# A change to a kernel

A Trainium2 kernel in raw Bass. Each change is traced through the code before it is run; then its result is given, and at the end why.

## The inputs

From the reference program:

~~~python
kernel_name = 'mk_perceiver_d2_seqx_r2_0c2e60'
~~~

The reference program's inputs, by name, type and shape:

~~~text
x: float32 [4, 128, 512]
ctx_1024: float32 [4, 2048, 512]
L0_xattn_Wq: float32 [512, 512]
L0_xattn_bq: float32 [512]
L0_xattn_Wk: float32 [512, 512]
L0_xattn_bk: float32 [512]
L0_xattn_Wv: float32 [512, 512]
L0_xattn_bv: float32 [512]
L0_xattn_Wo: float32 [512, 512]
L0_xattn_bo: float32 [512]
L0_attn_W_in: float32 [2320, 512]
L0_attn_conv_w: float32 [1280, 4]
L0_attn_conv_b: float32 [1280]
L0_attn_dt_bias: float32 [16]
L0_attn_A_log: float32 [16]
L0_attn_D_param: float32 [16]
L0_attn_norm_w: float32 [1024]
L0_attn_W_out: float32 [512, 1024]
L0_ffn_gate_w: float32 [8, 512]
L0_ffn_gate_b: float32 [8]
L0_ffn_expert_bias: float32 [8]
L0_ffn_w1: float32 [8, 512, 2048]
L0_ffn_b1: float32 [8, 2048]
L0_ffn_w2: float32 [8, 2048, 512]
L0_ffn_b2: float32 [8, 512]
L1_xattn_w_q: float32 [512, 512]
L1_xattn_b_q: float32 [512]
L1_xattn_w_kv: float32 [512, 1024]
L1_xattn_b_kv: float32 [1024]
L1_xattn_w_out: float32 [512, 512]
L1_xattn_b_out: float32 [512]
L1_attn_Wq: float32 [512, 512]
L1_attn_bq: float32 [512]
L1_attn_Wk: float32 [512, 512]
L1_attn_bk: float32 [512]
L1_attn_Wv: float32 [512, 512]
L1_attn_bv: float32 [512]
L1_attn_Wo: float32 [512, 512]
L1_attn_bo: float32 [512]
L1_ffn_gate_w: float32 [8, 512]
L1_ffn_w_gate: float32 [8, 256, 512]
L1_ffn_w_up: float32 [8, 256, 512]
L1_ffn_w_down: float32 [8, 512, 256]
~~~

## The kernel

This version passes the check below. Parts that the changes do not touch are left out, as marked.

~~~python
from contextlib import ExitStack
import math
import concourse.bass as bass
from concourse import mybir
F32 = mybir.dt.float32
ALU = mybir.AluOpType
ACT = mybir.ActivationFunctionType
AX = mybir.AxisListType
P = 128
B = 4
T = B * P
D = 512
KD = D // P
Z = 2048
ZB = 512
NZB = Z // ZB
ZC = Z // P
H = 16
DK = D // H
G = H // 4
DI = 1024
# ... lines 22 to 25 left out
E = 8
# ... lines 27 to 32 left out
COL = {}
_n = 0
for _name, _w in (("bq0", 4), ("bk0", 4), ("bq1", 4), ("bk1", 4), ("bv1x", 4), ("bq2", 4), ("bk2", 4),
                  ("conv_w", CB * TAPS), ("conv_b", CB), ("b1", E * FF // P),
                  ("gate0", KD * E), ("gate1", KD * E)):
    COL[_name] = (_n, _n + _w)
    _n += _w
# ... lines 40 to 46 stand in the diff
    _n += _w
NROW = _n
class Tiles:
    def __init__(self, sems, plan, banks=8):
        self.ready, self.read = sems[0], {"act": sems[1], "dve": sems[2]}
        self.banks = banks
        self.number, self.reader, self.count = {}, {}, {}
# ... lines 54 to 60 left out
    def bank(self, key):
        return self.number[key] % self.banks
# ... lines 63 to 67 left out
    def wait_ready(self, eng, key):
        eng.wait_ge(self.ready, self.number[key] + 1)
    def wait_read(self, eng, key):
        eng.wait_ge(self.read[self.reader[key]], self.count[key])
    def signal(self, key):
        return self.read[self.reader[key]]
def build(nc, a, out):
    ctx = ExitStack()
    with ctx:
        def sb(name, shape):
# ... lines 78 to 88 stand in the diff
        causal = sb("causal", [P, 4, P])
        ones8 = sb("ones8", [E, P])
        ramp8 = sb("ramp8", [P, E])
        stats = sb("stats", [P, B, 6])
        mv = sb("mv", [P, B, 2])
        small = sb("small", [P, 8, B])
        gat = sb("gat", [P, 6, B * E])
# ... lines 96 to 111 stand in the diff
            v = arena[0:dt_p, at * 512:at * 512 + n]
            if len(shape) == 2:
                v = v.rearrange("p (a b) -> p a b", a=shape[0])
# ... lines 115 to 134 stand in the diff
        sig = part(56, 4, D)
        dtx = part(0, B, DI)
        xD = part(9, B, DI)
        seg = part(27, 4, 4 * P)
        decay = part(31, 4, 4 * P)
        GT = part(35, B, P)
# ... lines 141 to 147 stand in the diff
        hT = [part(8 * NW + 4 * n, 4, T) for n in range(2)]
        b2 = part(8 * NW + 8, D, dt_p=E)
        onehotT = part(8 * NW + 9, T, dt_p=E)
# ... lines 151 to 168 left out
        ps = ctx.enter_context(nc.psum_tensor("ps", [P, 8, 512], F32))
        def col(name, i=0):
            return cols[:, COL[name][0] + i:COL[name][0] + i + 1]
        def row(name):
            return rows[:, ROW[name][0]:ROW[name][1]]
        consts_made = sem("consts_made")
        consts_loaded = sem("consts_loaded")
        x_loaded = sem("x_loaded")
        w0_loaded = sem("w0_loaded")
# ... lines 178 to 180 left out
        rstd_guess = [sem(f"rstd_guess{n}") for n in range(6)]
        xn_ready = [sem(f"xn_ready{n}") for n in range(6)]
# ... lines 183 to 205 stand in the diff
        conv_acc = sem("conv_acc")
        conv_ready = sem("conv_ready")
# ... lines 208 to 249 left out
        tiles1 = Tiles(s1, plan1)
# ... lines 251 to 265 left out
        tiles2 = Tiles(s2, plan2)
# ... lines 267 to 283 left out
        QSCALE = 1.0 / math.sqrt(DK)
# ... lines 285 to 287 left out
        def _(sp):
            def wait_in_loop(semaphore, value):
                sp.wait_ge(semaphore, value)
# ... lines 291 to 311 stand in the diff
            with sp.Fori(0, E) as e:
                for q in range(4):
# ... lines 314 to 318 left out
            sp.wait_ge(quarter_done, 4 * E + NW)
            sp.wait_ge(y_added, E + 1)
            sp.dma_start(ctx_head, a["ctx_head"]).then_inc(wDE_loaded, 16)
# ... lines 322 to 325 left out
            sp.wait_ge(tiles3.ready, tiles3.number[("o4", B - 1)] + 1)
# ... lines 327 to 332 left out
            sp.wait_ge(y_added, E + 1 + B)
            sp.dma_start(out.rearrange("b p d -> p b d"), X[:]).then_inc(stored, 16)
            sp.wait_ge(stored, 16)
        @block.gpsimd
        def _(pool):
            pool.memset(ident[:], 0.0).then_inc(consts_made, 1)
            pool.memset(upper[:], 1.0).then_inc(consts_made, 1)
# ... lines 340 to 345 stand in the diff
            pool.affine_select(out=ident[:], in_=ident[:], compare_op=ALU.not_equal, fill=1.0,
                               base=0, pattern=[[-1, P]], channel_multiplier=1).then_inc(consts_made, 1)
            pool.affine_select(out=upper[:], in_=upper[:], compare_op=ALU.is_ge, fill=0.0,
                               base=0, pattern=[[1, P]], channel_multiplier=-1).then_inc(consts_made, 1)
            pool.affine_select(out=later[:], in_=later[:], compare_op=ALU.is_gt, fill=0.0,
                               base=0, pattern=[[-1, P]], channel_multiplier=1).then_inc(consts_made, 1)
# ... lines 352 to 359 stand in the diff
        def _(act):
            steps = [0]
            def step(ins):
                steps[0] += 1
                ins.then_inc(act_step, 1)
                act.wait_ge(act_step, steps[0])
            def rstd_start(n):
                act.wait_ge(var_ready[n], 1)
                step(act.activation(small[:, 1], small[:, 0], ACT.Ln))
                act.activation(small[:, 1], small[:, 1], ACT.Exp, scale=-0.5).then_inc(rstd_guess[n], 1)
            def turn_read(tiles, st, dst):
                for b in range(B):
                    tiles.wait_ready(act, (st, "turn", b))
                    act.activation(dst[:, :, b * P:(b + 1) * P],
# ... lines 374 to 406 stand in the diff
            act.wait_ge(pad_zero, 1)
            preb = pre.rearrange("p m (b t) -> p m b t", b=B)
            for m in range(CB):
                tiles2.wait_ready(act, ("xbc", m))
                act.activation(preb[:, m, :, TAPS - 1:], ps[:, tiles2.bank(("xbc", m))].rearrange("p (b t) -> p b t", b=B),
                               ACT.Copy).then_inc(tiles2.read["act"], 1)
            act.wait_ge(dt_in, 1)
            act.activation(dts[:, 2], dts[:, 1], ACT.Exp, scale=-1.0).then_inc(dt_step_act, 1)
            act.wait_ge(dt_in, 2)
            act.activation(dts[:, 4], dts[:, 3], ACT.Ln).then_inc(dt_step_act, 1)
            act.activation(rinv[:, 0], row("a_log"), ACT.Exp).then_inc(dt_step_act, 1)
# ... lines 418 to 457 left out
            with act.Fori(0, E) as e:
                for q in range(4):
                    act.wait_ge(quarter_done, e * 4 + q - 1 + NW)
                    for m in range(4):
                        act.wait_ge(h_tile, e * 16 + q * 4 + m + 1)
                        act.activation(hT[q % 2][:, m], ps[:, m % 2], ACT.Relu,
                                       bias=cols[:, bass.ds(e * 16 + (COL["b1"][0] + 4 * q + m), 1)])\
                           .then_inc(h_written, 1)
            def small_attention(st, norm, kbias, wait_w):
                rstd_start(norm)
                turn_read(tiles3, "n" + st, xnT)
                for m in range(G):
                    tiles3.wait_ready(act, ("k" + st, m))
                    act.activation(kT[:, m], ps[:, tiles3.bank(("k" + st, m))], ACT.Identity,
                                   bias=col(kbias, m)).then_inc(tiles3.read["act"], 1)
# ... lines 473 to 504 left out
            tiles3.wait_ready(act, "choiceT")
            act.activation(choiceT[:], ps[0:E, tiles3.bank("choiceT")], ACT.Copy).then_inc(tiles3.read["act"], 1)
# ... lines 507 to 513 left out
        def _(dve):
            steps = [0]
# ... lines 516 to 527 left out
            def layernorm(n):
# ... lines 529 to 537 left out
                for b in range(B):
                    dve.tensor_scalar(xn[:, b], X[:, b], mv[:, b, 0:1], small[:, 1, b:b + 1],
                                      ALU.subtract, ALU.mult).then_inc(xn_ready[n], 1)
            def add_output(tiles, st, bias=None):
# ... lines 542 to 545 left out
                for b in range(B):
                    tiles.wait_ready(dve, (st, b))
                    ins = dve.tensor_tensor(X[:, b], ps[:, tiles.bank((st, b))], X[:, b], ALU.add)
                    ins.then_inc(tiles.read["dve"], 1)
                tiles.wait_read(dve, (st, B - 1))
            dve.wait_ge(consts_made, 10)
            dve.wait_ge(x_loaded, 16)
            layernorm(0)
# ... lines 554 to 605 stand in the diff
                tiles2.wait_ready(dve, ("dt", b))
                dve.tensor_tensor(dts[:, 0, b * H:(b + 1) * H], ps[:, tiles2.bank(("dt", b)), 0:H],
                                  row("dt_bias"), ALU.add).then_inc(tiles2.read["dve"], 1)
            tiles2.wait_read(dve, ("dt", B - 1))
            step(dve.tensor_scalar(dts[:, 8], dts[:, 0], -1.0, None, ALU.mult))
            dve.tensor_tensor(dts[:, 1], dts[:, 0], dts[:, 8], ALU.max).then_inc(dt_in, 1)
            dve.wait_ge(dt_step_act, 1)
            dve.tensor_scalar(dts[:, 3], dts[:, 2], 1.0, None, ALU.add).then_inc(dt_in, 1)
# ... lines 614 to 698 left out
            def gating(tiles, st, bias):
                for b in range(B):
                    tiles.wait_ready(dve, (st, b))
                    o = slice(b * E, (b + 1) * E)
                    src = ps[:, tiles.bank((st, b)), 0:E]
# ... lines 704 to 742 left out
            def small_attention(st, norm, qbias, vbias, obias):
# ... lines 744 to 760 left out
                for b in range(B):
                    for g in range(G):
                        n = b * G + g
                        tiles3.wait_ready(dve, ("s" + st, b, g))
                        src = ps[:, tiles3.bank(("s" + st, b, g))]
# ... lines 766 to 786 left out
                    src = ps[:, tiles3.bank(("pv" + st, b))]
# ... lines 788 to 820 left out
            tiles3.wait_read(dve, "choiceT")
# ... lines 822 to 840 left out
        def _(pe):
            def turn(tiles, st, src, wait):
                for b in range(B):
                    wait(b)
                    tiles.wait_free(pe, (st, "turn", b))
                    for k in range(KD):
                        ins = pe.transpose(ps[:, tiles.bank((st, "turn", b)), k * P:(k + 1) * P],
                                           src[:, b, k * P:(k + 1) * P], ident[:])
                    ins.then_inc(tiles.ready, 1)
            def by_channel(tiles, key, w, m, xT, width=P):
                tiles.wait_free(pe, key)
                for k in range(KD):
                    ins = pe.matmul(ps[:, tiles.bank(key)], w[:, k, m * P:(m + 1) * P], xT[:, k],
                                    start=(k == 0), stop=(k == KD - 1))
                ins.then_inc(tiles.ready, 1)
            def by_token(tiles, key, xT, b, w, lo, hi, chunks=KD):
                tiles.wait_free(pe, key)
                for k in range(chunks):
# ... lines 859 to 872 stand in the diff
            pe.sem_inc(expert_done, 2)
            pe.sem_inc(spread, 2)
            pe.sem_inc(hu_ready, 4)
# ... lines 876 to 948 stand in the diff
            tiles2.wait_read(pe, ("n1", "turn", B - 1))
            pe.wait_ge(wB_loaded, 48)
# ... lines 951 to 1102 left out
            tiles3.wait_free(pe, "choiceT")
            for b in range(B):
                ins = pe.transpose(ps[0:E, tiles3.bank("choiceT"), b * P:(b + 1) * P], choice[:, b], ident[:])
            ins.then_inc(tiles3.ready, 1)
            tiles3.wait_read(pe, "choiceT")
# ... lines 1108 to 1130 left out
def _chunks(w):
    i, o = w.shape
    return w.reshape(i // 128, 128, o).transpose(1, 0, 2)
def kernel(**inputs):
# ... lines 1135 to 1139 left out
    kvw, kvb = v["L1_xattn_w_kv"], v["L1_xattn_b_kv"]
    ctx = v["ctx_1024"]
    w_in = v["L0_attn_W_in"].T
    d_xbc, d_dt = DI, DI + CB * P
    arrays = {
# ... lines 1145 to 1152 stand in the diff
        "w1": v["L0_ffn_w1"].reshape(E, KD, P, 4, FQ).transpose(0, 3, 2, 1, 4),
        "w2": v["L0_ffn_w2"].reshape(E, 4, 4, P, D).transpose(0, 1, 3, 2, 4),
        "b2": v["L0_ffn_b2"],
# ... lines 1156 to 1164 left out
    gates = [v[n].T.reshape(KD, P, E).transpose(1, 0, 2).reshape(P, KD * E) for n in ("L0_ffn_gate_w", "L1_ffn_gate_w")]
    arrays["cols"] = np.concatenate([
        _cols(v["L0_xattn_bq"]), _cols(v["L0_xattn_bk"]), _cols(v["L1_xattn_b_q"]), _cols(kvb[:D]), _cols(kvb[D:]),
# ... lines 1168 to 1174 stand in the diff
    assert arrays["in_cols"].shape == (P, NCOL)
    nc = bacc.Bacc("TRN2", target_bir_lowering=False, num_devices=1)
# ... lines 1177 to 1182 left out
~~~

## The check

Each version is built for the chip and then run in the instruction-level simulator with its race detector on. The run must end, and the outputs must be finite and agree with the reference within bounds. A version can fail by a data race, a semaphore race, a deadlock, NaN or inf, wrong values, a read of memory that it has not written, or a refusal by the build. The simulator fills memory that was never written with NaN and refuses most reads of bytes that still belong to an earlier tile.

## Change 1, to the kernel above

~~~diff
--- before.py
+++ after.py
@@ -40,7 +40,7 @@
 NCOL = _n
 ROW = {}
 _n = 0
-for _name, _w in (("bv0", D), ("bo0", D), ("bv1", D), ("bo1", D), ("bv2", D), ("bo2", D),
+for _name, _w in (("bo0", D), ("bv1", D), ("bo1", D), ("bv2", D), ("bo2", D),
                   ("norm_w", DI), ("d_param", DI), ("dt_bias", H), ("a_log", H),
                   ("gate_b", E), ("expert_b", E)):
     ROW[_name] = (_n, _n + _w)
@@ -78,11 +78,16 @@
             return ctx.enter_context(nc.sbuf_tensor(name, shape, F32))
         def sem(name):
             return ctx.enter_context(nc.semaphore(name))
+        F32R = mybir.dt.float32r
+        def overlay(name, at, shape, dt=F32):
+            size = 4 * math.prod(shape[1:])
+            assert at + size <= OVERLAY, name
+            return nc.alloc_sbuf_tensor_at(name, shape, dt, offset=overlay_at + at)
         X = sb("X", [P, B, D])
         xn = sb("xn", [P, B, D])
-        xnT = sb("xnT", [P, KD, T])
         cols = sb("cols", [P, NCOL])
-        rows = sb("rows", [P, NROW])
+        bv0 = sb("bv0", [P, D])
+        heads_of = sb("heads_of", [P, 4])
         ident = sb("ident", [P, P])
         upper = sb("upper", [P, P])
         later = sb("later", [P, P])
@@ -96,16 +101,40 @@
         topv = sb("topv", [P, 4, B])
         onehot = sb("onehot", [P, B, E])
         choice = sb("choice", [P, B, E])
-        choiceT = sb("choiceT", [E, T])
-        choiceE = sb("choiceE", [E, 2, T])
         csum_blk = sb("csum_blk", [P, B * NZB, KD])
         csum = sb("csum", [P, KD, B])
         negmax = sb("negmax", [P, 2, 4])
-        rsum = sb("rsum", [P, H, 2])
+        rsum = sb("rsum", [P, 2, 4, 2])
+        osum = sb("osum", [P, 3, 4])
+        obuf = sb("obuf", [P, P])
         rinv = sb("rinv", [P, 4, H])
-        dts = sb("dts", [P, 10, B * H])
-        ARENA = 148 * 256
-        arena = sb("arena", [P, ARENA])
+        KB = 1024
+        OVERLAY = 178 * KB
+        overlay_at = -(-nc.sbuf_base // 32) * 32
+        sb("fence", [P, (OVERLAY + 32) // 4])
+        ctx_raw = overlay("ctx_raw", 0, [P, KD, ZB])
+        ctx_hi = overlay("ctx_hi", 8 * KB, [P, NZB, KD, ZB], F32R)
+        ctx_lo = overlay("ctx_lo", 40 * KB, [P, NZB, KD, ZB], F32R)
+        KT_hi = [overlay(f"KT_hi{n}", (72 + 16 * n) * KB, [P, Z], F32R) for n in range(2)]
+        KT_lo = [overlay(f"KT_lo{n}", (80 + 16 * n) * KB, [P, Z], F32R) for n in range(2)]
+        V = [overlay(f"V{n}", (104 + 16 * n) * KB, [P, ZC, 2, P], F32R) for n in range(2)]
+        xnT0 = overlay("xnT0", 120 * KB, [P, KD, T])
+        wq0 = overlay("wq0", 128 * KB, [P, KD, D])
+        probs = overlay("probs", 136 * KB, [P, Z])
+        probsT = overlay("probsT", 144 * KB, [P, 2, 2, 4, P], F32R)
+        w_raw = overlay("w_raw", 152 * KB, [P, 2 * KD, P])
+        w_hi = overlay("w_hi", 156 * KB, [P, 2, 2 * KD, P], F32R)
+        w_lo = overlay("w_lo", 164 * KB, [P, 2, 2 * KD, P], F32R)
+        q_heads = overlay("q_heads", 172 * KB, [P, 4, P])
+        q_hi = overlay("q_hi", 174 * KB, [P, 4, P], F32R)
+        q_lo = overlay("q_lo", 176 * KB, [P, 4, P], F32R)
+        ARENA = 136 * 256
+        arena = overlay("arena", 0, [P, ARENA])
+        xnT = overlay("xnT", 136 * KB, [P, KD, T])
+        rows = overlay("rows", 144 * KB, [P, NROW])
+        choiceT = overlay("choiceT", 165 * KB, [E, T])
+        choiceE = overlay("choiceE", 167 * KB, [E, 2, T])
+        dts = overlay("dts", 171 * KB, [P, 10, B * H])
         def part(at, *shape, dt_p=P):
             n = math.prod(shape)
             assert at * 512 + n <= ARENA, (at, shape)
@@ -115,20 +144,10 @@
             if len(shape) == 3:
                 v = v.rearrange("p (a b c) -> p a b c", a=shape[0], b=shape[1])
             return v
-        wk0 = part(0, KD, D)
-        wv0 = part(4, KD, D)
-        wo0 = part(8, KD, D)
-        qT0 = part(12, G, T)
-        qb = part(16, G, P)
-        ctx_in = part(17, 2, KD, ZB)
-        KT = part(25, G, Z)
-        wq0 = part(25, KD, D)
-        V = part(41, ZC, D)
-        probs = part(57, 2, Z)
-        probsT = part(65, ZC, P)
         w_zdt = part(0, KD, DI + H)
         w_xbc = part(9, KD, CB * P)
         w_out = part(19, DI // P, D)
+        wo0 = part(27, KD, D)
         pre = part(27, CB, B * (P + TAPS - 1))
         conv = part(38, CB, T)
         zsil = part(48, B, DI)
@@ -141,7 +160,7 @@
         gated = part(48, B, DI)
         gT = part(38, DI // P, T)
         xtok = part(60, B, DI)
-        sqj = part(68, DI)
+        sqj = part(36, DI)
         NW = 4
         w1q = [part(4 * n, KD, FQ) for n in range(NW)]
         w2q = [part(4 * (NW + n), 4, D) for n in range(NW)]
@@ -183,23 +202,32 @@
         s1 = [sem("s1_ready"), sem("s1_act"), sem("s1_dve")]
         s2 = [sem("s2_ready"), sem("s2_act"), sem("s2_dve")]
         s3 = [sem("s3_ready"), sem("s3_act"), sem("s3_dve")]
-        ctx_loaded = [sem("ctx_loaded0"), sem("ctx_loaded1")]
+        ctx_loaded = sem("ctx_loaded")
+        ctx_split = sem("ctx_split")
         ctx_summed = sem("ctx_summed")
-        k_tile = sem("k_tile")
-        k_written = sem("k_written")
-        v_tile = sem("v_tile")
-        v_written = sem("v_written")
-        q_copied = sem("q_copied")
+        w_loaded = sem("w_loaded")
+        w_split = sem("w_split")
+        pool_step = sem("pool_step")
+        q_ready = sem("q_ready")
+        q_masked = sem("q_masked")
+        q_hi_made = sem("q_hi_made")
+        w_hi_made = sem("w_hi_made")
+        ctx_hi_made = sem("ctx_hi_made")
+        kv_tile = sem("kv_tile")
+        kv_hi = sem("kv_hi")
+        kv_lo = sem("kv_lo")
         scores_ready = sem("scores_ready")
+        max_part = sem("max_part")
         max_ready = sem("max_ready")
         probs_ready = sem("probs_ready")
         turned = sem("turned")
-        probsT_act = sem("probsT_act")
-        probsT_dve = sem("probsT_dve")
+        probsT_hi = sem("probsT_hi")
+        probsT_lo = sem("probsT_lo")
         pv_done = sem("pv_done")
+        norm_step = sem("norm_step")
         o_written = sem("o_written")
-        max_part = sem("max_part")
-        norm_step = sem("norm_step")
+        wo0_loaded = sem("wo0_loaded")
+        rows_loaded = sem("rows_loaded")
         wB_loaded = sem("wB_loaded")
         z_sig = sem("z_sig")
         conv_sig = sem("conv_sig")
@@ -291,21 +319,42 @@
                 sp.sem_inc(sp_waited, 1)
             sp.dma_start(X[:], a["x"].rearrange("b p d -> p b d")).then_inc(x_loaded, 16)
             sp.dma_start(cols[:], a["cols"]).then_inc(consts_loaded, 16)
-            sp.dma_start(rows[:], a["rows"]).then_inc(consts_loaded, 16)
-            sp.dma_start(wq0, a["wq0"]).then_inc(w0_loaded, 16)
-            sp.dma_start(wk0, a["wk0"]).then_inc(w0_loaded, 16)
-            sp.dma_start(wv0, a["wv0"]).then_inc(w0_loaded, 16)
-            sp.dma_start(wo0, a["wo0"]).then_inc(w0_loaded, 16)
-            with sp.Fori(0, B) as b:
-                for n in range(NZB):
-                    wait_in_loop(v_tile, (b * NZB + n) * 4 + 4)
-                    wait_in_loop(ctx_summed, b * NZB + n + 1)
-                    sp.dma_start(ctx_in[:, n % 2], a["ctxT"][bass.ds(b, 1), n].rearrange("o p k z -> (o p) k z"))\
-                      .then_inc(ctx_loaded[n % 2], 16)
-            sp.wait_ge(o_written, B + 1)
-            sp.wait_ge(tiles2.ready, tiles2.number[("o0", B - 1)] + 1)
+            sp.dma_start(bv0[:], a["bv0"]).then_inc(consts_loaded, 16)
+            sp.dma_start(wq0[:], a["wq0"]).then_inc(w0_loaded, 16)
+            def load_weights(n, group):
+                if n is not None:
+                    wait_in_loop(w_split, n)
+                sp.dma_start(w_raw[:], a["w_kv0"][group]).then_inc(w_loaded, 16)
+            def load_context(m, batch, j):
+                if m is not None:
+                    wait_in_loop(ctx_split, m)
+                    wait_in_loop(ctx_summed, m)
+                sp.dma_start(ctx_raw[:], a["ctxT"][batch, j]).then_inc(ctx_loaded, 16)
+            load_weights(None, 0)
+            load_context(None, 0, 0)
+            load_weights(1, 1)
+            for j in range(1, NZB):
+                load_context(j, 0, j)
+            def loads(b, last):
+                for g in range(G):
+                    if not last or g < 2:
+                        load_weights(b * G + (g + 2), (g + 2) % G)
+                    if g >= 1 and not last:
+                        for j in ([0] if g == 1 else [1, 2, 3] if g == 2 else []):
+                            m = b * NZB + (NZB + j)
+                            wait_in_loop(ctx_split, m)
+                            wait_in_loop(ctx_summed, m)
+                            sp.dma_start(ctx_raw[:], a["ctxT"][bass.ds(b + 1, 1), j].rearrange("o p k z -> (o p) k z"))\
+                              .then_inc(ctx_loaded, 16)
+            with sp.Fori(0, B - 1) as b:
+                loads(b, False)
+            loads(B - 1, True)
+            sp.wait_ge(kv_tile, 2 * NZB * G * B)
+            sp.dma_start(wo0, a["wo0"]).then_inc(wo0_loaded, 16)
             for dst, src in ((w_xbc, "w_xbc"), (w_zdt, "w_zdt"), (w_out, "w_out")):
                 sp.dma_start(dst, a[src]).then_inc(wB_loaded, 16)
+            sp.wait_ge(o_written, B * G + 2)
+            sp.dma_start(rows[:], a["rows"]).then_inc(rows_loaded, 16)
             sp.wait_ge(tiles2.ready, tiles2.number[("mo", B - 1)] + 1)
             sp.wait_ge(tiles2.read["dve"], tiles2.count[("mo", B - 1)])
             sp.dma_start(b2, a["b2"]).then_inc(b2_loaded, 16)
@@ -340,6 +389,9 @@
             pool.memset(later[:], 1.0).then_inc(consts_made, 1)
             pool.memset(causal[:], 0.0).then_inc(consts_made, 1)
             pool.memset(ones8[:], 1.0).then_inc(consts_made, 1)
+            for r in range(4):
+                pool.memset(heads_of[:, r:r + 1], 0.0)
+                pool.memset(heads_of[r * DK:(r + 1) * DK, r:r + 1], 1.0)
             pool.iota(ramp8[:], [[-1, E]], base=E, channel_multiplier=0, allow_small_or_imprecise_dtypes=True)\
                 .then_inc(consts_made, 1)
             pool.wait_ge(consts_made, 6)
@@ -352,8 +404,53 @@
             pool.affine_select(out=causal[:], in_=causal[:], compare_op=ALU.is_gt, fill=-MASK,
                                base=0, pattern=[[0, 4], [-1, P]], channel_multiplier=1)\
                 .then_inc(consts_made, 1)
+            def split(hi, lo, raw, steps, sem_out, sem_step):
+                pool.tensor_copy(hi, raw).then_inc(sem_step, 1)
+                pool.wait_ge(sem_step, steps)
+                pool.tensor_tensor(lo, raw, hi.bitcast(F32), ALU.subtract).then_inc(sem_out, 1)
+            def split_weights(n, slot):
+                pool.wait_ge(w_loaded, (n + 1) * 16)
+                split(w_hi[:, slot], w_lo[:, slot], w_raw[:], n + 1, w_split, w_hi_made)
+            def split_context(m, j):
+                pool.wait_ge(ctx_loaded, (m + 1) * 16)
+                split(ctx_hi[:, j], ctx_lo[:, j], ctx_raw[:], m + 1, ctx_split, ctx_hi_made)
+            def split_queries(n, src):
+                pool.tensor_tensor(q_heads[:], src, heads_of[:].unsqueeze(2).to_broadcast([P, 4, P]), ALU.mult)\
+                    .then_inc(q_masked, 1)
+                pool.wait_ge(q_masked, n + 1)
+                split(q_hi[:], q_lo[:], q_heads[:], n + 1, q_ready, q_hi_made)
+            def queries(batch, g):
+                v = xn[:, batch, g * P:(g + 1) * P] if isinstance(batch, int) else \
+                    xn[:, bass.ds(batch, 1), g * P:(g + 1) * P].rearrange("p o t -> p (o t)")
+                return v.unsqueeze(1).to_broadcast([P, 4, P])
+            pool.wait_ge(w0_loaded, 16)
+            split_weights(0, 0)
+            split_context(0, 0)
+            split_weights(1, 1)
+            tiles1.wait_read(pool, ("q0", G - 1))
+            split_queries(0, queries(0, 0))
+            for j in range(1, NZB):
+                split_context(j, j)
+            def batch_splits(b, last):
+                for g in range(G):
+                    n = b * G + g
+                    if not last or g < 2:
+                        pool.wait_ge(kv_tile, n * 8 + 8)
+                        split_weights(n + 2, g % 2)
+                    if g == 2 and not last:
+                        for j in range(3):
+                            pool.wait_ge(kv_tile, b * 32 + 2 * (12 + j + 1))
+                            split_context(b * NZB + (NZB + j), j)
+                    if not last or g < G - 1:
+                        pool.wait_ge(scores_ready, n * 8 + 8)
+                        split_queries(n + 1, queries(b + 1 if g == G - 1 else b, (g + 1) % G))
+                    if g == 2 and not last:
+                        pool.wait_ge(kv_tile, b * 32 + 32)
+                        split_context(b * NZB + (NZB + 3), 3)
+            with pool.Fori(0, B - 1) as b:
+                batch_splits(b, False)
+            batch_splits(B - 1, True)
             pool.wait_ge(tiles2.ready, tiles2.number[("o0", B - 1)] + 1)
-            pool.wait_ge(o_written, B + 1)
             pool.memset(pre.rearrange("p m (b t) -> p m b t", b=B)[:, :, :, 0:TAPS - 1], 0.0)\
                 .then_inc(pad_zero, 1)
         @block.scalar
@@ -374,33 +471,51 @@
                                    ps[:, tiles.bank((st, "turn", b))].rearrange("p (k t) -> p k t", k=KD),
                                    ACT.Copy).then_inc(tiles.read["act"], 1)
             rstd_start(0)
-            turn_read(tiles1, "n0", xnT)
+            turn_read(tiles1, "n0", xnT0)
             act.wait_ge(consts_loaded, 32)
-            with act.Fori(0, B) as b:
-                for n in range(NZB):
-                    for g in range(G):
-                        act.wait_ge(k_tile, b * NZB * G + n * G + g + 1)
-                        act.activation(KT[:, g, n * ZB:(n + 1) * ZB], ps[:, g % 2], ACT.Identity,
-                                       bias=col("bk0", g)).then_inc(k_written, 1)
-                def exps(h):
-                    act.wait_ge(max_ready, b * H + h + 1)
-                    if h >= 2:
-                        act.wait_ge(turned, (b * H + h - 1) * 4)
-                    for c in range(2):
-                        act.activation(probs[:, h % 2, c * 1024:(c + 1) * 1024],
-                                       ps[:, 2 * c:2 * c + 2].rearrange("p a z -> p (a z)"), ACT.Exp,
-                                       bias=negmax[:, h % 2, 0:1], accum_out=rsum[:, h, c:c + 1])\
-                           .then_inc(probs_ready, 1)
-                def turn_half(h):
-                    for j in range(0, 4, 2):
-                        act.wait_ge(turned, (b * H + h) * 4 + j + 1)
-                        act.activation(probsT[:, 4 * j:4 * j + 4], ps[:, 4 + j % 2].rearrange("p (c q) -> p c q", c=4),
-                                       ACT.Copy).then_inc(probsT_act, 1)
-                for h in range(H + 1):
-                    if h < H:
-                        exps(h)
-                    if h >= 1:
-                        turn_half(h - 1)
+            def k_rounded(t, g, j):
+                act.wait_ge(kv_tile, 2 * t + 1)
+                act.activation(KT_hi[g % 2][:, j * ZB:(j + 1) * ZB], ps[:, 7], ACT.Identity, bias=col("bk0", g))\
+                   .then_inc(kv_hi, 1)
+            def v_rounded(t, g, j):
+                act.wait_ge(kv_tile, 2 * t + 2)
+                act.activation(V[g % 2][:, 4 * j:4 * j + 4, 0], ps[:, 7].rearrange("p (c d) -> p c d", c=4), ACT.Copy)\
+                   .then_inc(kv_hi, 1)
+            def exps(s, i):
+                act.wait_ge(max_ready, s + 1)
+                act.wait_ge(turned, 4 * s + 4)
+                for c in range(2):
+                    act.activation(probs[:, c * 1024:(c + 1) * 1024],
+                                   ps[:, 2 * c:2 * c + 2].rearrange("p a z -> p (a z)"), ACT.Exp,
+                                   bias=negmax[:, i % 2, 0:1], accum_out=rsum[:, (i // 4) % 2, i % 4, c:c + 1])\
+                       .then_inc(probs_ready, 1)
+            def probs_rounded(s, quarters):
+                for q in quarters:
+                    act.wait_ge(turned, 4 * s + (q + 1 + 4))
+                    act.wait_ge(pv_done, 4 * s + (q + 1))
+                    act.activation(probsT[:, q % 2, 0], ps[:, 4 + q % 2].rearrange("p (c q) -> p c q", c=4), ACT.Copy)\
+                       .then_inc(probsT_hi, 1)
+            def head(s, i, before=True, scores=True, project=True):
+                g, j = (i // 4 + 1) % G, i % 4
+                if before:
+                    probs_rounded(s - 1, (0, 1))
+                if project:
+                    k_rounded(s + 4, g, j)
+                if before:
+                    probs_rounded(s - 1, (2, 3))
+                if scores:
+                    exps(s, i)
+                if project:
+                    v_rounded(s + 4, g, j)
+            for j in range(NZB):
+                k_rounded(j, 0, j)
+                v_rounded(j, 0, j)
+            head(0, 0, before=False)
+            with act.Fori(0, B - 1) as b:
+                for i in range(1, H + 1):
+                    head(b * H + i, i)
+            for i in range(1, H + 1):
+                head((B - 1) * H + i, i, scores=i < H, project=i < H - G)
             turn_read(tiles2, "a0", xnT)
             rstd_start(1)
             turn_read(tiles2, "n1", xnT)
@@ -554,52 +669,85 @@
             dve.wait_ge(consts_loaded, 32)
             for m in range(G):
                 tiles1.wait_ready(dve, ("q0", m))
-                dve.tensor_scalar(qT0[:, m], ps[:, tiles1.bank(("q0", m))], col("bq0", m), QSCALE,
+                dve.tensor_scalar(xn[:, :, m * P:(m + 1) * P],
+                                  ps[:, tiles1.bank(("q0", m))].rearrange("p (b t) -> p b t", b=B), col("bq0", m), QSCALE,
                                   ALU.add, ALU.mult).then_inc(tiles1.read["dve"], 1)
             tiles1.wait_read(dve, ("q0", G - 1))
-            with dve.Fori(0, B) as b:
-                dve.wait_ge(o_written, b + 1)
-                dve.tensor_copy(qb, qT0[:, :, bass.ds(b * P, P)]).then_inc(q_copied, 1)
-                for n in range(NZB):
-                    dve.wait_ge(ctx_loaded[n % 2], (b * 2 + n // 2 + 1) * 16)
-                    dve.tensor_reduce(csum_blk[:, bass.ds(b * NZB + n, 1)].rearrange("p o k -> p (o k)"), ctx_in[:, n % 2], AX.X, ALU.add)\
-                       .then_inc(ctx_summed, 1)
-                    for c in range(4):
-                        dve.wait_ge(v_tile, b * ZC + n * 4 + c + 1 + 8)
-                        dve.tensor_tensor(V[:, n * 4 + c], ps[:, 2 + c % 2], row("bv0"), ALU.add)\
-                           .then_inc(v_written, 1)
-                def maxima(h):
-                    for c in range(2):
-                        dve.wait_ge(scores_ready, (b * H + h) * 2 + c + 1)
-                        ins = dve.tensor_reduce(negmax[:, h % 2, 1 + c:2 + c],
-                                                ps[:, 2 * c:2 * c + 2], AX.XY, ALU.max)
-                    ins.then_inc(max_part, 1)
-                    dve.wait_ge(max_part, b * H + h + 1)
-                    dve.tensor_scalar(negmax[:, h % 2, 0:1], negmax[:, h % 2, 1:2], negmax[:, h % 2, 2:3], -1.0,
-                                      ALU.max, ALU.mult).then_inc(max_ready, 1)
-                def turn_half(h):
-                    for j in range(1, 4, 2):
-                        dve.wait_ge(turned, (b * H + h) * 4 + j + 1)
-                        dve.tensor_copy(probsT[:, 4 * j:4 * j + 4],
-                                        ps[:, 4 + j % 2].rearrange("p (c q) -> p c q", c=4))\
-                           .then_inc(probsT_dve, 1)
-                for h in range(H + 1):
-                    if h < H:
-                        maxima(h)
-                    if h >= 1:
-                        turn_half(h - 1)
-                dve.wait_ge(probs_ready, (b + 1) * 2 * H + 2)
-                dve.tensor_tensor(rinv[:, 0], rsum[:, :, 0], rsum[:, :, 1], ALU.add).then_inc(norm_step, 1)
-                dve.wait_ge(norm_step, b * 3 + 1)
-                dve.tensor_scalar(rinv[:, 1], rinv[:, 0], 1e-10, None, ALU.add).then_inc(norm_step, 1)
-                dve.wait_ge(norm_step, b * 3 + 2)
-                dve.reciprocal(rinv[:, 2], rinv[:, 1]).then_inc(norm_step, 1)
-                dve.wait_ge(norm_step, b * 3 + 3)
-                dve.wait_ge(pv_done, (b + 1) * H)
-                dve.tensor_tensor(xn[:, bass.ds(b, 1)].rearrange("p o (h d) -> p (o h) d", h=H),
-                                  ps[:, 6].rearrange("p (h d) -> p h d", h=H),
-                                  rinv[:, 2].unsqueeze(2).to_broadcast([P, H, DK]), ALU.mult)\
-                   .then_inc(o_written, 1)
+            def k_rest(t, g, j):
+                dve.wait_ge(kv_hi, 2 * t + 1)
+                o = slice(j * ZB, (j + 1) * ZB)
+                dve.scalar_tensor_tensor(KT_lo[g % 2][:, o], ps[:, 7], col("bk0", g), KT_hi[g % 2][:, o].bitcast(F32),
+                                         ALU.add, ALU.subtract).then_inc(kv_lo, 1)
+            def v_rest(t, g, j):
+                dve.wait_ge(kv_hi, 2 * t + 2)
+                dve.tensor_tensor(V[g % 2][:, 4 * j:4 * j + 4, 1], ps[:, 7].rearrange("p (c d) -> p c d", c=4),
+                                  V[g % 2][:, 4 * j:4 * j + 4, 0].bitcast(F32), ALU.subtract).then_inc(kv_lo, 1)
+            def context_sum(m):
+                dve.wait_ge(ctx_loaded, m * 16 + 16)
+                dst = csum_blk[:, m] if isinstance(m, int) else \
+                    csum_blk[:, bass.ds(m, 1)].rearrange("p o k -> p (o k)")
+                dve.tensor_reduce(dst, ctx_raw[:], AX.X, ALU.add).then_inc(ctx_summed, 1)
+            def maxima(s, i):
+                for c in range(2):
+                    dve.wait_ge(scores_ready, 2 * s + c + 1)
+                    ins = dve.tensor_reduce(negmax[:, i % 2, 1 + c:2 + c], ps[:, 2 * c:2 * c + 2], AX.XY, ALU.max)
+                ins.then_inc(max_part, 1)
+                dve.wait_ge(max_part, s + 1)
+                dve.tensor_scalar(negmax[:, i % 2, 0:1], negmax[:, i % 2, 1:2], negmax[:, i % 2, 2:3], -1.0,
+                                  ALU.max, ALU.mult).then_inc(max_ready, 1)
+            def probs_rest(s, quarters):
+                for q in quarters:
+                    dve.wait_ge(probsT_hi, 4 * s + (q + 1))
+                    dve.tensor_tensor(probsT[:, q % 2, 1], ps[:, 4 + q % 2].rearrange("p (c q) -> p c q", c=4),
+                                      probsT[:, q % 2, 0].bitcast(F32), ALU.subtract).then_inc(probsT_lo, 1)
+            def group_output(n, i, batch):
+                g = (i // 4) % G
+                O = ps[:, 6, (g % 2) * 256:(g % 2 + 1) * 256].rearrange("p (h a d) -> p h a d", h=4, a=2)
+                o4 = obuf[:].rearrange("p (h d) -> p h d", h=4)
+                steps_n = [0]
+                def own(ins):
+                    steps_n[0] += 1
+                    ins.then_inc(norm_step, 1)
+                    dve.wait_ge(norm_step, n * 6 + steps_n[0])
+                dve.wait_ge(pv_done, n * 16 + 16 + 2)
+                own(dve.tensor_tensor(osum[:, 0], rsum[:, g % 2, :, 0], rsum[:, g % 2, :, 1], ALU.add))
+                own(dve.tensor_scalar(osum[:, 1], osum[:, 0], 1e-10, None, ALU.add))
+                own(dve.reciprocal(osum[:, 2], osum[:, 1]))
+                own(dve.tensor_tensor(o4, bv0[:, g * P:(g + 1) * P].rearrange("p (h d) -> p h d", h=4),
+                                      osum[:, 0].unsqueeze(2).to_broadcast([P, 4, DK]), ALU.mult))
+                own(dve.tensor_tensor(o4, O[:, :, 0], o4, ALU.add))
+                own(dve.tensor_tensor(o4, O[:, :, 1], o4, ALU.add))
+                dst = xn[:, batch, g * P:(g + 1) * P] if isinstance(batch, int) else \
+                    xn[:, bass.ds(batch, 1), g * P:(g + 1) * P].rearrange("p o t -> p (o t)")
+                dve.tensor_tensor(dst.rearrange("p (h d) -> p h d", h=4), o4,
+                                  osum[:, 2].unsqueeze(2).to_broadcast([P, 4, DK]), ALU.mult).then_inc(o_written, 1)
+            def head(s, i, b=None, before=True, scores=True, project=True, more_context=True):
+                g, j = (i // 4 + 1) % G, i % 4
+                if scores:
+                    maxima(s, i)
+                if before:
+                    probs_rest(s - 1, (0, 1))
+                if project:
+                    k_rest(s + 4, g, j)
+                if before:
+                    probs_rest(s - 1, (2, 3))
+                if more_context and 9 <= i <= 12:
+                    context_sum(b * NZB + (NZB + i - 9))
+                if project:
+                    v_rest(s + 4, g, j)
+                if before and i % 4 == 0:
+                    group_output(b * G + (i // 4 - 1), i - 1, b)
+            for j in range(NZB):
+                context_sum(j)
+                k_rest(j, 0, j)
+                v_rest(j, 0, j)
+            head(0, 0, before=False)
+            with dve.Fori(0, B - 1) as b:
+                for i in range(1, H + 1):
+                    head(b * H + i, i, b)
+            for i in range(1, H + 1):
+                head((B - 1) * H + i, i, B - 1, scores=i < H, project=i < H - G, more_context=False)
+            dve.wait_ge(rows_loaded, 16)
             add_output(tiles2, "o0", "bo0")
             layernorm(1)
             for b in range(B):
@@ -859,14 +1007,12 @@
                     ins = pe.matmul(ps[:, tiles.bank(key), 0:hi - lo], xT[:, k, b * P:(b + 1) * P], w[:, k, lo:hi],
                                     start=(k == 0), stop=(k == chunks - 1))
                 ins.then_inc(tiles.ready, 1)
-            pe.sem_inc(v_tile, 8)
-            pe.sem_inc(ctx_summed, 2)
-            pe.sem_inc(k_written, 2)
-            pe.sem_inc(v_written, 2)
+            pe.sem_inc(kv_lo, 1)
             pe.sem_inc(probs_ready, 2)
-            pe.sem_inc(probsT_act, 1)
-            pe.sem_inc(probsT_dve, 1)
-            pe.sem_inc(o_written, 1)
+            pe.sem_inc(turned, 4)
+            pe.sem_inc(probsT_lo, 2)
+            pe.sem_inc(pv_done, 2)
+            pe.sem_inc(o_written, 2)
             pe.sem_inc(quarter_done, NW)
             pe.sem_inc(h_written, 2)
             pe.sem_inc(y_added, 1)
@@ -876,73 +1022,103 @@
             pe.wait_ge(consts_made, 10)
             turn(tiles1, "n0", xn, lambda b: pe.wait_ge(xn_ready[0], b + 1))
             tiles1.wait_read(pe, ("n0", "turn", B - 1))
-            pe.wait_ge(w0_loaded, 64)
+            pe.wait_ge(w0_loaded, 16)
             for m in range(G):
-                by_channel(tiles1, ("q0", m), wq0, m, xnT)
+                by_channel(tiles1, ("q0", m), wq0, m, xnT0)
             tiles1.wait_read(pe, ("q0", G - 1))
-            with pe.Fori(0, B) as b:
-                pe.wait_ge(probs_ready, b * 2 * H + 2)
-                for n in range(NZB):
-                    pe.wait_ge(ctx_loaded[n % 2], (b * 2 + n // 2 + 1) * 16)
-                    for g in range(G):
-                        pe.wait_ge(k_written, b * NZB * G + n * G + g + 1)
-                        for k in range(KD):
-                            ins = pe.matmul(ps[:, g % 2], wk0[:, k, g * P:(g + 1) * P], ctx_in[:, n % 2, k],
-                                            start=(k == 0), stop=(k == KD - 1))
-                        ins.then_inc(k_tile, 1)
-                        c = g
-                        pe.wait_ge(v_written, b * ZC + n * 4 + c + 1)
-                        for k in range(KD):
-                            ins = pe.matmul(ps[:, 2 + c % 2], ctx_in[:, n % 2, k, c * P:(c + 1) * P], wv0[:, k],
-                                            start=(k == 0), stop=(k == KD - 1))
-                        ins.then_inc(v_tile, 1)
-                pe.wait_ge(q_copied, b + 1)
-                pe.wait_ge(k_written, (b + 1) * NZB * G + 2)
-                pe.wait_ge(v_written, (b + 1) * ZC + 2)
-                def scores(h):
-                    g, r = h // 4, h % 4
-                    for c in range(2):
-                        pe.wait_ge(probs_ready, (b * H + h) * 2 + c + 1)
-                        for z in range(2 * c, 2 * c + 2):
-                            ins = pe.matmul(ps[:, z], qb[r * DK:(r + 1) * DK, g, :],
-                                            KT[r * DK:(r + 1) * DK, g, z * ZB:(z + 1) * ZB], start=True, stop=True)
-                        ins.then_inc(scores_ready, 1)
-                def turn_probs(h, j):
-                    pe.wait_ge(probs_ready, (b * H + h) * 2 + j // 2 + 3)
-                    if j % 2 == 0:
-                        pe.wait_ge(probsT_act, (b * H + h) * 2 + j // 2 + 1)
-                    else:
-                        pe.wait_ge(probsT_dve, (b * H + h) * 2 + j // 2 + 1)
-                    for c in range(4 * j, 4 * j + 4):
-                        ins = pe.transpose(ps[:, 4 + j % 2, (c % 4) * P:(c % 4 + 1) * P],
-                                           probs[:, h % 2, c * P:(c + 1) * P], ident[:])
-                    ins.then_inc(turned, 1)
-                def values(h, j):
-                    if j % 2 == 0:
-                        pe.wait_ge(probsT_act, (b * H + h) * 2 + j // 2 + 2)
-                    else:
-                        pe.wait_ge(probsT_dve, (b * H + h) * 2 + j // 2 + 2)
-                    if h == 0 and j == 0:
-                        pe.wait_ge(o_written, b + 1)
-                    for c in range(4 * j, 4 * j + 4):
-                        ins = pe.matmul(ps[:, 6, h * DK:(h + 1) * DK], probsT[:, c],
-                                        V[:, c, h * DK:(h + 1) * DK], start=(c == 0), stop=(c == ZC - 1))
-                    if j == 3:
-                        ins.then_inc(pv_done, 1)
-                for h in range(H + 1):
-                    if h < H:
-                        scores(h)
-                    if h >= 1:
-                        turn_probs(h - 1, 0)
-                        turn_probs(h - 1, 1)
-                        values(h - 1, 0)
-                        turn_probs(h - 1, 2)
-                        values(h - 1, 1)
-                        turn_probs(h - 1, 3)
-                        values(h - 1, 2)
-                        values(h - 1, 3)
-            turn(tiles2, "a0", xn, lambda b: pe.wait_ge(o_written, B + 1))
+            def three(out, a_hi, a_lo, b_hi, b_lo, first, last):
+                pe.matmul(out, a_hi, b_hi, start=first, stop=False)
+                pe.matmul(out, a_hi, b_lo, start=False, stop=False)
+                return pe.matmul(out, a_lo, b_hi, start=False, stop=last)
+            def project_k(t, g, j):
+                pe.wait_ge(kv_lo, 2 * t + 1)
+                if j == 0:
+                    pe.wait_ge(w_split, group_of(t) + 1)
+                if g == 0:
+                    pe.wait_ge(ctx_split, block_of(t, j))
+                for k in range(KD):
+                    ins = three(ps[:, 7], w_hi[:, g % 2, k], w_lo[:, g % 2, k], ctx_hi[:, j, k], ctx_lo[:, j, k],
+                                k == 0, k == KD - 1)
+                ins.then_inc(kv_tile, 1)
+            def project_v(t, g, j):
+                pe.wait_ge(kv_lo, 2 * t + 2)
+                for c in range(4):
+                    for k in range(KD):
+                        o = slice(c * P, (c + 1) * P)
+                        ins = three(ps[:, 7, o], ctx_hi[:, j, k, o], ctx_lo[:, j, k, o],
+                                    w_hi[:, g % 2, KD + k], w_lo[:, g % 2, KD + k], k == 0, k == KD - 1)
+                ins.then_inc(kv_tile, 1)
+            def scores_of(s, i):
+                g, r = (i // 4) % G, i % 4
+                if r == 0:
+                    pe.wait_ge(q_ready, group_of(s) + 1)
+                    pe.wait_ge(kv_lo, 2 * s + 8 + 1)
+                for c in range(2):
+                    pe.wait_ge(probs_ready, 2 * s + c + 1)
+                    for z in range(2 * c, 2 * c + 2):
+                        o = slice(z * ZB, (z + 1) * ZB)
+                        ins = three(ps[:, z], q_hi[:, r], q_lo[:, r], KT_hi[g % 2][:, o], KT_lo[g % 2][:, o], True, True)
+                    ins.then_inc(scores_ready, 1)
+            def turn_probs(s, q):
+                pe.wait_ge(probs_ready, 2 * s + (q // 2 + 3))
+                pe.wait_ge(probsT_lo, 4 * s + (q + 1))
+                for c in range(4 * q, 4 * q + 4):
+                    ins = pe.transpose(ps[:, 4 + q % 2, (c % 4) * P:(c % 4 + 1) * P],
+                                       probs[:, c * P:(c + 1) * P], ident[:])
+                ins.then_inc(turned, 1)
+            def values(s, i, q):
+                g, r = (i // 4) % G, i % 4
+                pe.wait_ge(probsT_lo, 4 * s + (q + 3))
+                if q == 0 and r == 0:
+                    pe.wait_ge(o_written, group_of(s) + 1)
+                at = (g % 2) * 256 + r * 2 * DK
+                both = ps[:, 6, at:at + 2 * DK].rearrange("p (a d) -> p a d", a=2)
+                for c in range(4 * q, 4 * q + 4):
+                    pe.matmul(both, probsT[:, q % 2, 0, c % 4], V[g % 2][:, c, :, r * DK:(r + 1) * DK],
+                              start=(c == 0), stop=False)
+                    ins = pe.matmul(both[:, 0], probsT[:, q % 2, 1, c % 4], V[g % 2][:, c, 0, r * DK:(r + 1) * DK],
+                                    start=False, stop=(c == ZC - 1))
+                ins.then_inc(pv_done, 1)
+            now = [None, 0]
+            def group_of(s):
+                return s // 4 if isinstance(s, int) else now[0] * G + now[1] // 4
+            def block_of(t, j):
+                return (t // 16) * NZB + j + 1 if isinstance(t, int) else (now[0] + 1) * NZB + j + 1
+            def head(s, i, before=True, scores=True, project=True):
+                g, j = (i // 4 + 1) % G, i % 4
+                if scores:
+                    now[1] = i
+                    scores_of(s, i)
+                if before:
+                    turn_probs(s - 1, 0)
+                    turn_probs(s - 1, 1)
+                if project:
+                    now[1] = i + 4
+                    project_k(s + 4, g, j)
+                if before:
+                    now[1] = i - 1
+                    values(s - 1, i - 1, 0)
+                    turn_probs(s - 1, 2)
+                    values(s - 1, i - 1, 1)
+                    turn_probs(s - 1, 3)
+                if project:
+                    project_v(s + 4, g, j)
+                if before:
+                    values(s - 1, i - 1, 2)
+                    values(s - 1, i - 1, 3)
+            for j in range(NZB):
+                project_k(j, 0, j)
+                project_v(j, 0, j)
+            head(0, 0, before=False)
+            with pe.Fori(0, B - 1) as b:
+                now[0] = b
+                for i in range(1, H + 1):
+                    head(b * H + i, i)
+            for i in range(1, H + 1):
+                head((B - 1) * H + i, i, scores=i < H, project=i < H - G)
+            turn(tiles2, "a0", xn, lambda b: pe.wait_ge(o_written, B * G + 2))
             tiles2.wait_read(pe, ("a0", "turn", B - 1))
+            pe.wait_ge(wo0_loaded, 16)
             for b in range(B):
                 by_token(tiles2, ("o0", b), xnT, b, wo0, 0, D)
             turn(tiles2, "n1", xn, lambda b: pe.wait_ge(xn_ready[1], b + 1))
@@ -1145,8 +1321,11 @@
         "x": v["x"],
         "ctxT": ctx.reshape(B, NZB, ZB, KD, P).transpose(0, 1, 4, 3, 2),
         "ctx_head": ctx[:, :P].reshape(B, P, KD, P).transpose(3, 2, 0, 1).reshape(P, KD, T),
-        "wq0": _chunks(v["L0_xattn_Wq"].T), "wk0": _chunks(v["L0_xattn_Wk"].T),
-        "wv0": _chunks(v["L0_xattn_Wv"].T), "wo0": _chunks(v["L0_xattn_Wo"].T),
+        "wq0": _chunks(v["L0_xattn_Wq"].T),
+        "w_kv0": np.stack([_chunks(v[n].T).reshape(P, KD, G, P) for n in ("L0_xattn_Wk", "L0_xattn_Wv")])
+            .transpose(3, 1, 0, 2, 4).reshape(G, P, 2 * KD, P),
+        "bv0": np.broadcast_to(v["L0_xattn_bv"], (P, D)),
+        "wo0": _chunks(v["L0_xattn_Wo"].T),
         "w_xbc": _chunks(w_in[:, d_xbc:d_dt]),
         "w_zdt": _chunks(np.concatenate([w_in[:, :DI], w_in[:, d_dt:]], axis=1)),
         "w_out": _chunks(v["L0_attn_W_out"].T),
@@ -1168,7 +1347,7 @@
         _cols(v["L1_attn_bq"]), _cols(v["L1_attn_bk"]), conv_w, _cols(v["L0_attn_conv_b"]),
         _cols(v["L0_ffn_b1"].reshape(-1)), *gates], axis=1)
     arrays["rows"] = np.broadcast_to(np.concatenate([
-        v["L0_xattn_bv"], v["L0_xattn_bo"], kvb[D:], v["L1_xattn_b_out"], v["L1_attn_bv"], v["L1_attn_bo"],
+        v["L0_xattn_bo"], kvb[D:], v["L1_xattn_b_out"], v["L1_attn_bv"], v["L1_attn_bo"],
         v["L0_attn_norm_w"], np.repeat(v["L0_attn_D_param"], HD), v["L0_attn_dt_bias"], v["L0_attn_A_log"],
         v["L0_ffn_gate_b"], v["L0_ffn_expert_bias"]])[None], (P, NROW))
     arrays = {f"in_{n}": np.ascontiguousarray(x) for n, x in arrays.items()}
~~~

### Trace

1. Hunks, in order.
- `ROW` loses `bv0`; `NROW` = 4656 floats.
- `F32R`, `overlay`, new tiles `bv0`, `heads_of`.
- A 178 KiB `fence` carries the overlays; `arena` shrinks from 74 to 68 units of 2 KiB.
- `wo0` moves to unit 27, `sqj` to unit 36.
- New semaphores for hi/lo splits.
- SP: single-buffered `w_raw`, `ctx_raw`; late `wo0`, `rows`.
- Pool: eight `heads_of` memsets; splits of weights, context, queries; one `o_written` wait removed.
- ACT, DVE, PE: a new head pipeline, banks 0-3 scores, 4-5 transposes, 6 values, 7 projections; new presets.
- Host: `w_kv0`, `bv0`.

2. Space. `X`, `xn` 16384; `cols` 1080 (taking `CB`=10, `TAPS`=4, 128 `b1` columns; those constants are left out); `bv0` 2048; `heads_of` 16; `ident`, `upper`, `later` 1536; `causal` 2048; `ones8` through `gat` 1568; `topv` through `rinv` 1552. That is 26232, plus `fence` 182304, total 208536 against about 212800. It fits by about 4300 bytes. `xtok` ends at unit 68, equal to the limit. `rows` ends at 144 KiB + 18624 bytes, below `choiceT` at 165 KiB; `dts` ends at 173.5 KiB. Lines 151 to 168 and the users of `sqj` are left out.

3. The new memsets and their neighbours. For r=0, `pool.memset(heads_of[:, r:r + 1], 0.0)` writes column 0 on partitions 0-127. The next instruction, `pool.memset(heads_of[r * DK:(r + 1) * DK, r:r + 1], 1.0)`, writes column 0 on partitions 0-31, the same bytes. For r=3 the overlap is partitions 96-127 of column 3. Does anything order the two writes? Neither carries `then_inc`, and no wait stands between them. The Trainium skill, "GPSIMD Engine Reference", states that a Pool instruction completes only when its data has landed, and that this completion gates semaphore waiters but does not hold back the next Pool instruction. It also says a core takes its shares in turn, which lessens the danger on silicon, but it gives no landing order for two writes. Every other printed Pool rewrite has a wait: `pool.wait_ge(consts_made, 6)` precedes the selects, `pool.wait_ge(sem_step, steps)` sits inside `split`. Finding: four overlapping write pairs with issue order alone between them, at the very start of the Pool stream. The count 6 is five older memsets plus the `iota`, and 10 adds four selects.

4. Bank 7. `kv_lo` is preset to 1. `project_k(0)` needs 1 and follows `tiles1.wait_read(pe, ("q0", G - 1))`. `project_v(0)` needs 2, which is `k_rest(0)`. `project_k(63)` needs 127, which is `v_rest(62)`. ACT waits on `kv_tile`, DVE on `kv_hi`, so the three engines alternate strictly.

5. Bank 6. `values` for head 4 (group 1) waits `o_written` ≥ 2, met by the preset alone. Can PE write columns 256-319 while `group_output(0)` reads columns 0-255? The Trainium skill, "PSUM — Partial Sum Buffer", counts disjoint columns of one bank as a collision. But `values(4, 4, 0)` first waits `probsT_lo` ≥ 19, which with preset 2 is the 17th increment, `probs_rest(4, 0)` in DVE `head(5)`. DVE reaches that only after both `own(...)` waits on the PSUM reads in `head(4)`. In the other direction `dve.wait_ge(pv_done, n * 16 + 16 + 2)` is 18 for n=0 and 258 for n=15, all 16 quarters of the group. Closed. Heads accumulate one after another, so `start=(c == 0)` clears bits only of finished sums; `project_v` likewise.

6. Banks 0-5 and `probs`. `exps(s)` waits `turned` ≥ 4s+4 (preset 4): every transpose of head s-1 has read `probs`. Scores half c waits `probs_ready` ≥ 2s+c+1 (preset 2), the matching exp of s-1. `turn_probs(s, q)` waits `probsT_lo` ≥ 4s+q+1, the DVE read two quarters back in the same bank. `probs_rounded` waits `pv_done` ≥ 4s+q+1, the values two quarters back in slot `q % 2`. All line up.

7. `V` and `KT` slots. At head 4, `v_rounded(8, 2, 0)` writes `V[0]` chunks 0-3 while head 3 still reads `V[0]`. PE issues `values(3, 3, 0)` before `project_v(8)`, whose last matmul raises `kv_tile`; the Trainium skill, "PSUM — Partial Sum Buffer", states matmuls complete in program order. The remaining quarters read chunks 8-15. `scores_of(60)` waits `kv_lo` ≥ 129, exactly 128 increments plus the preset. `V[1]` covers `xnT0` and `wq0`, first written at t=4, after the q0 matmuls.

8. Loads and splits, b=0. Weights n+2 are split after `kv_tile` ≥ 8n+8 and loaded after `w_split` ≥ n+2. Context 4 loads after `ctx_split` and `ctx_summed` reach 4; Pool splits it at `kv_tile` ≥ 26 (t=12, head 8); DVE sums it at i=9; context 5 then loads, and so on to context 7 at i=12. Pool splits queries 3 after `scores_ready` ≥ 24 (head 11), which PE head 12 needs, and `project_k(16)` needs `ctx_split` ≥ 5, reached earlier. No cycle appears. The last batch loads and splits weights 14 and 15 on both sides. One DMA at a time is in flight on `ctx_loaded` and on `w_loaded`.

9. Hand-over to the arena. After `kv_tile` ≥ 128 SP writes bytes 0-62 KiB, over the context buffers only; `KT` starts at 72 KiB. The last `context_sum` precedes a `v_rest` that PE waits on. `rows` loads after `o_written` ≥ 18 and DVE waits `rows_loaded`. The removed Pool wait is implied by `("o0", B - 1)`, which follows PE's wait for 18. `xnT` is written by `turn_read` before its reads.

10. Operands and values. Pool touches SBUF only; `k_rest`, `v_rest`, `probs_rest` take one PSUM input each. `xn[:, b, g*P:...]` holds queries and is overwritten by outputs only after `q_ready`. The bias term `bv0 * osum[:, 0]` times `osum[:, 2]` restores the old result. Whether the builder accepts float32r outputs on Pool, ACT and DVE, the Trainium skill does not say.

11. Weighing. The head pipeline closes at every wait traced. The one printed place with no ordering line is step 3, reached on every schedule within the first Pool instructions. A refusal over float32r or loop registers would come earlier but rests on nothing printed. The forecast is a data race reported on `heads_of`; a pass remains possible if same-queue writes are accepted as ordered.

Verdict before the run: it fails with a data race (chance of passing: 27 in 100).

### Result

The version failed with a data race.

~~~text
RaceCondition: Single-core race (core 0)
WRITE(heads_of) without proper synchronization with prior op WRITE(heads_of) which is Pool instruction #10, but this WRITE is only synchronized with Pool instructions through #4.
Prior Instruction I-291 :  PL Memset out=[dt.float32@heads_of_set:[[4, 128], [1, 1]]] mode=Const constant=0 
Current Instruction I-292 :  PL Memset out=[dt.float32@heads_of_set:[[4, 32], [1, 1]]] mode=Const constant=1065353216 
~~~

## Trying a fix

Step 3 found this fault: I-291 is the zero memset of column 0 and I-292 the memset of ones on its first 32 partitions. A repair has to supply a wait or an explicit drain between the two kinds. The printed lines leave `pool_step` unused.

~~~diff
--- before.py
+++ after.py
@@ -390,7 +390,8 @@
             pool.memset(causal[:], 0.0).then_inc(consts_made, 1)
             pool.memset(ones8[:], 1.0).then_inc(consts_made, 1)
+            pool.memset(heads_of[:], 0.0).then_inc(pool_step, 1)
+            pool.wait_ge(pool_step, 1)
             for r in range(4):
-                pool.memset(heads_of[:, r:r + 1], 0.0)
-                pool.memset(heads_of[r * DK:(r + 1) * DK, r:r + 1], 1.0)
+                pool.memset(heads_of[r * DK:(r + 1) * DK, r:r + 1], 1.0).then_inc(pool_step, 1)
             pool.iota(ramp8[:], [[-1, E]], base=E, channel_multiplier=0, allow_small_or_imprecise_dtypes=True)\
                 .then_inc(consts_made, 1)
@@ -429,4 +430,5 @@
             split_weights(1, 1)
             tiles1.wait_read(pool, ("q0", G - 1))
+            pool.wait_ge(pool_step, 5)
             split_queries(0, queries(0, 0))
             for j in range(1, NZB):
~~~

One zero memset lands before the four memsets of ones, which touch different columns and partitions and so need no order among themselves. The wait for 5 counts all five before the first read, and later reads follow it. `consts_made` keeps its counts of 6 and 10, and no space is added. The remaining risk is a fault in the head pipeline or the overlays that the early stop hid; the printed waits there close, so a pass is likelier. Chance of passing: 73 in 100.

The patched version failed with a data race.

~~~text
RaceCondition: Serialization hazard (Pool instruction with Q7 core 0 writing SBUF partitions 32-47 then Pool instruction with Q7 core 2 writing SBUF partitions 32-47): the earlier instruction is Pool instruction #12 and engine Pool is only synchronized with Pool instructions through #10 when the current instruction issues; two Q7 cores both reading, or both writing, the same 16 SBUF partitions at the same time can corrupt data and hang the Pool engine (seen on trn2 hardware). Make the Pool engine wait for the earlier instruction's completion before it issues the current one.
Earlier instruction:
I-294 :  PL Memset out=[dt.float32@heads_of_set+129:[[4, 32], [1, 1]]] mode=Const constant=1065353216  update:S[pool_step]++1
Current instruction:
I-297 :  PL Iota out=[dt.float32@ramp8_set:[[8, 128], [1, 8]]] pattern=[[-1, 8]] base=8 channel_multiplier=0  update:S[consts_made]++1
~~~

### A second try, on top of the first

The run shows the overlapping writes of the first try's cause gone; its patch fell short by placing the wait for 5 too late. The earlier instruction, Pool #12 (I-294), is the memset for r=1. It starts at partition 32, so its Q7 core 0 writes 32-47. The current one, I-297, is the `iota` into `ramp8` from partition 0, whose core 2 writes 32-47. Pool is synchronized only through #10, the zero memset, by `pool.wait_ge(pool_step, 1)`. The memsets for r=2 and r=3 have the same conflict with the `iota`. The four among themselves touch separate partitions. A repair has to make Pool wait for all four before the `iota`; moving the wait for 5 there cures all three pairs and still covers `split_queries`.

~~~diff
--- before.py
+++ after.py
@@ -394,4 +394,5 @@
             for r in range(4):
                 pool.memset(heads_of[r * DK:(r + 1) * DK, r:r + 1], 1.0).then_inc(pool_step, 1)
+            pool.wait_ge(pool_step, 5)
             pool.iota(ramp8[:], [[-1, E]], base=E, channel_multiplier=0, allow_small_or_imprecise_dtypes=True)\
                 .then_inc(consts_made, 1)
@@ -430,5 +431,4 @@
             split_weights(1, 1)
             tiles1.wait_read(pool, ("q0", G - 1))
-            pool.wait_ge(pool_step, 5)
             split_queries(0, queries(0, 0))
             for j in range(1, NZB):
~~~

`pool_step` reaches 5 only after the zero memset and all four offset memsets, so none is in flight when the `iota` starts. The other printed Pool instructions start at partition 0, which keeps each core on its own partitions. The wait needs no other engine, so it adds no deadlock, and no count or space changes. A fault in the later pipeline or the overlays may still have been hidden; the waits traced there close. Chance of passing: 76 in 100.

The patched version passed the check.

The run confirms both orders: zeros before ones, and ones before the `iota`. No chip ran it. The patch cures the fault and keeps the whole change, giving up any overlap of the `heads_of` memsets with the `iota`. "make Pool wait for all four before the `iota`" overstates: r=0 starts at partition 0, so only r=1 to 3 need it; "all four offset memsets" are likewise three.

## Why change 1 failed

The first rule is in the Trainium skill, "GPSIMD Engine Reference": consecutive Pool instructions are no barrier between Q7 cores, so an instruction that reads bytes which a different core wrote needs a wait on that write's completion. The checker asks for that wait or an explicit drain before every Pool rewrite, also where the same cores do both writes, as in the reported pair for r=0. In the original kernel, `pool.wait_ge(consts_made, 6)` gave the rewrites of `ident`, `upper`, `later` and `causal` that wait; `heads_of` did not exist.

The second rule concerns partitions rather than bytes. Q7 cores are counted from the operand's start partition, so two Pool instructions with different start partitions can put two cores on the same 16 partitions, even in different tensors. The wait for 6 came after the `iota` and could not help; no printed constant was built from a shifted start before the change.

A chip is exposed to both (not run). For r=1, cores 0-1 write ones to partitions 32-63 while cores 2-3 may still be writing zeros there; a late zero would blank that head's queries. Two cores writing the same 16 partitions at once can also corrupt data or hang the Pool engine.

The trace in hindsight. Step 3 decided the first failure, with the right lines. One clause there is false: "which lessens the danger on silicon". That holds for r=0 alone; for r=1, 2, 3 the ones start at partitions 32, 64, 96 and are written by cores 0-1, the zeros there by cores 2-3, 4-5, 6-7. The same count from the start partition was missed for the `iota` that follows the loop, and the first try missed it too. In the patched version the read in `split_queries` also comes after the wait for 5. Step 2 rested on guessed `CB` and `TAPS` and on left-out lines. The runs settle that the build accepts the space, the loop registers and the float32r outputs, the last of which step 10 had left open, and that the checker does not treat same-queue Pool writes as ordered.

To carry over. When a change adds a Pool instruction that rewrites or reads bytes an earlier Pool instruction wrote, such as a fill followed by a partial overwrite, check that a wait before the second covers the completion of the first. Where a Pool instruction starts at another partition than an earlier one that may still be in flight, check also which Q7 core serves each 16 partitions, whatever the tensor. Put a wait between the two where different cores would both read, or both write, the same 16. Then recount every wait on the semaphore used.
